# A change to a kernel

A Trainium2 kernel in raw Bass. Each change is traced through the code before it is run; then its result is given, and at the end why.

## The inputs

From the reference program:

~~~python
kernel_name = 'mk_adaln_d1_jaxref_r8_2b9e6b'
~~~

The reference program's inputs, by name, type and shape:

~~~text
L0_attn_x: float32 [16, 512, 128]
L0_attn_ln_g: float32 [128]
L0_attn_ln_b: float32 [128]
L0_attn_Wq: float32 [128, 1024]
L0_attn_Wk: float32 [128, 1024]
L0_attn_Wv: float32 [128, 1024]
L0_attn_Wo: float32 [1024, 128]
L0_ffn_w_gate: float32 [352, 128]
L0_ffn_w_up: float32 [352, 128]
L0_ffn_w_down: float32 [128, 352]
L0_c: float32 [16, 128]
L0_wmod: float32 [128, 768]
~~~

## The kernel

This version passes the check below. Parts that the changes do not touch are left out, as marked.

~~~python
from contextlib import ExitStack
import numpy as np
import concourse.bass as bass
from concourse import mybir
F32 = mybir.dt.float32
I32 = mybir.dt.int32
ALU = mybir.AluOpType
ACT = mybir.ActivationFunctionType
AX_X = mybir.AxisListType.X
P = 128
B = 16
NC = 4
D = 128
H = 16
HP = H // 2
DH = 64
R = 8
NMOD = 6
SA, CA, GA, SB, CB, GB = range(NMOD)
LN_EPS = 1e-5
RIDGE_EPS = 1e-4
DECAY = 0.9
SCALE = 0.125
FI = 352
QB = 16
NBF = D // QB
NBI = FI // QB
MIDS = (0.25, 0.75, 1.25, 1.75, 2.5, 3.5, 5.0)
STEPS = (0.5, 0.5, 0.5, 0.5, 1.0, 1.0, 2.0)
FI_CHUNKS = [(0, 128), (128, 128), (256, FI - 256)]
GB_N = 4
G = B // GB_N
T = GB_N * NC
HB = 32
KEPT = 8
BANK = 512
def wait_apart(eng, sem, count, passed):
    eng.wait_ge(sem, count)
    eng.sem_inc(passed, 1)
class Chain:
    def __init__(self, eng, sem):
        self.eng, self.sem, self.n, self.base = eng, sem, 0, 0
    def inc(self, ins):
        ins.then_inc(self.sem, 1)
        self.n += 1
        return self.n
    def wait(self, n=None):
        self.eng.wait_ge(self.sem, self.base + (self.n if n is None else n))
    def link(self, ins):
        self.inc(ins)
        self.wait()
def make_identity(nc, pool, ident, sem, count, value=1.0):
    nc.gpsimd.memset(ident, 0.0).then_inc(sem, 1)
    pool.wait_ge(sem, count + 1)
    nc.gpsimd.affine_select(out=ident, in_=ident, compare_op=ALU.not_equal, fill=value, base=0,
                            pattern=[[-1, ident.shape[1]]], channel_multiplier=1).then_inc(sem, 1)
def bcast(ap, dim, n):
    a = ap.unsqueeze(dim)
    shape = list(a.shape)
    shape[dim] = n
    return a.to_broadcast(shape)
def token_stats(nc, ch, x, raw, mv, done, passed):
    for t in range(NC):
        ch.inc(nc.vector.bn_stats(raw[:, t], x[:, t]))
    wait_apart(ch.eng, ch.sem, ch.base + ch.n, passed)
    for t in range(NC):
        last = nc.vector.bn_aggr(mv[:, t], raw[:, t:t + 1])
    last.then_inc(done, 1)
def rsqrt_on_pool(nc, pool, rstd, var, nhalf, sem, n):
    nc.gpsimd.tensor_scalar(rstd, var, LN_EPS, None, ALU.add).then_inc(sem, 1)
    pool.wait_ge(sem, n + 1)
    return nc.gpsimd.tensor_tensor(rstd, rstd, nhalf, ALU.pow)
class HiddenInput:
    SETS_LINKS = GB_N * NC + 1
# ... lines 75 to 91 left out
        self.ready, self.stored = sem("hidden_ready"), sem("hidden_stored")
    def load(self, sp, n, i, s_x1, s_mod):
        at = slice(n * GB_N, (n + 1) * GB_N)
        sp.dma_start(self.x[i], s_x1[at].rearrange("b p c d -> p b c d")).then_inc(self.loaded[i], 16)
        sp.dma_start(self.md[i], s_mod[at, SB:CB + 1, :].partition_broadcast(P)).then_inc(self.loaded[i], 16)
    def store(self, sp, n, i, count, s_h):
        sp.wait_ge(self.ready, count)
        sp.dma_start(s_h[n * GB_N:(n + 1) * GB_N].rearrange("b p c d -> p b c d"), self.x[i]).then_inc(self.stored, 16)
    def pool(self, pool, k):
        pool.wait_ge(self.stat_ok, GB_N * (k + 1))
        rsqrt_on_pool(self.nc, pool, self.rstd, self.mv[:, :, :, 1], self.nhalf, self.pool_chain, k).then_inc(self.rstd_ok, 1)
    def vector(self, dve, ch, k, i, passed):
        V, x, md = self.nc.vector, self.x[i], self.md[i]
# ... lines 105 to 116 left out
def front_pass(nc, x, ln_g, ln_b, c, wmod, s_mod, s_c, s_xnt, s_base):
    with ExitStack() as ctx:
        sb = lambda name, shape, dt=F32: ctx.enter_context(nc.sbuf_tensor("f_" + name, shape, dt))
        ps = lambda name, shape: ctx.enter_context(nc.psum_tensor("f_" + name, shape, F32))
        sem = lambda name: ctx.enter_context(nc.semaphore("f_" + name))
        ident = sb("ident", [P, P])
# ... lines 123 to 144 left out
        LOADS, STORES = 16 * GB_N, 16 * 3 * GB_N
        AHEAD, EVAC_AHEAD = 2 * GB_N, 2
        CONSTS = 16 * 4
        with nc.Block() as block:
            @block.sync
            def _(sp):
                def load_x(b, s, bb):
                    sp.dma_start(xs[s][:, bb], x[b].rearrange("(c p) d -> p c d", p=P)).then_inc(x_in[s], 16)
                def load_md(b, s, bb):
                    sp.dma_start(md[s][:, bb], s_mod[b, 0:3, :].partition_broadcast(P)).then_inc(md_in[s], 16)
# ... lines 155 to 164 left out
                def load(g, s):
                    for bb in range(GB_N):
                        b = g * GB_N + bb
                        sp.wait_ge(base_ok, b + 1)
                        load_x(b, s, bb)
                        load_md(b, s, bb)
                def store(g, s):
                    for bb in range(GB_N):
                        b = g * GB_N + bb
                        sp.wait_ge(evac_ok, b + 1 + EVAC_AHEAD)
                        sp.dma_start(s_xnt[b], xt[s][:, bb]).then_inc(saved[s], 16)
                        sp.dma_start(s_c[b], cm[s][:, bb]).then_inc(saved[s], 16)
                        sp.wait_ge(base_ok, b + 1 + AHEAD)
                        sp.dma_start(s_base[b], bs[s][:, bb]).then_inc(saved[s], 16)
# ... lines 179 to 190 left out
            def _(pool):
                make_identity(nc, pool, ident[:], ident_ok, 0)
                nc.gpsimd.memset(nhalf[:], -0.5).then_inc(pool_chain, 1)
                pool.wait_ge(pool_chain, 1)
                with pool.Fori(0, G) as g:
                    for k in range(2):
                        for bb in range(GB_N):
                            n = g * (2 * GB_N) + (k * GB_N + bb)
                            wait_apart(pool, stat_ok, n + 1, passed)
                            rsqrt_on_pool(nc, pool, rstd[k][:, bb], mv[k][:, bb, :, 1], nhalf[:], pool_chain,
                                          n + 1).then_inc(rstd_ok, 1)
            @block.scalar
            def _(act):
                act.wait_ge(const_in, CONSTS)
                nc.scalar.activation(c_act[:], c_sb[:], ACT.Silu).then_inc(c_silu, 1)
                act.wait_ge(c_turned, 1)
                nc.scalar.activation(c_t[:], p_ct[:], ACT.Copy).then_inc(c_t_ok, 1)
                act.wait_ge(mod_mm, 1)
                nc.scalar.activation(mod[:].rearrange("b (i m) d -> b i (m d)", i=2), p_m[:, :, 0:3 * D], ACT.Copy).then_inc(mod_raw, 1)
                with act.Fori(0, G // 2) as gg:
                    for s in range(2):
# ... lines 212 to 220 left out
                        for bb in range(GB_N):
                            act.wait_ge(mm_ok, g * (2 * GB_N) + (2 * bb + 1))
                            nc.scalar.activation(xt[s][:, bb], p_t[bb % 2][:], ACT.Copy)
                            act.wait_ge(mm_ok, g * (2 * GB_N) + (2 * bb + 2))
                            nc.scalar.activation(cm[s][:, bb], p_c[bb % 2][:], ACT.Copy).then_inc(evac_ok, 1)
            @block.tensor
            def _(pe):
                pe.wait_ge(ident_ok, 2)
                pe.wait_ge(c_silu, 1)
                nc.tensor.transpose(p_ct[:], c_act[:], ident[0:B, 0:B]).then_inc(c_turned, 1)
                pe.wait_ge(c_t_ok, 1)
                for i in range(2):
# ... lines 233 to 249 left out
            def _(dve):
# ... lines 251 to 262 left out
                ch.inc(nc.vector.tensor_scalar(mod[:, CA], mod[:, CA], 1.0, None, ALU.add))
                nc.vector.tensor_scalar(mod[:, CB], mod[:, CB], 1.0, None, ALU.add).then_inc(mod_ready, 1)
                first = ch.n
                per_group = GB_N * (2 * NC + 2 + 2)
                with dve.Fori(0, G // 2) as gg:
                    for s in range(2):
# ... lines 269 to 276 left out
                        for k in range(2):
# ... lines 278 to 281 left out
                            for bb in range(GB_N):
# ... lines 283 to 289 left out
                                else:
                                    ch.link(nc.vector.tensor_tensor(n_[:, bb], n_[:, bb], bcast(lng[:], 1, NC), ALU.mult))
                                    nc.vector.tensor_tensor(n_[:, bb], n_[:, bb], bcast(lnb[:], 1, NC), ALU.add).then_inc(xn_ok, 1)
                                    if bb == 0:
                                        dve.wait_ge(saved[s], gg * STORES + STORES)
# ... lines 295 to 298 left out
def fp4_blocks(nc, ch, jobs):
    last = {}
    def each(instruction, first=False):
        for k, job in enumerate(jobs):
            if not first:
                ch.wait(last[k])
            last[k] = ch.inc(instruction(*job[:5]))
    V = nc.vector
# ... lines 307 to 314 left out
    for k, (v, amax, scale, inv, step, done) in enumerate(jobs):
        ch.wait(last[k])
        V.tensor_tensor(v, v, bcast(scale, 2, QB), ALU.mult).then_inc(done, 1)
def fp4_weights(nc, ch, v, rows, nb, tmp):
    v3 = v[0:rows].rearrange("p (b k) -> p b k", k=QB)
    amax, scale, inv, mag, acc, t = (x[0:rows] for x in tmp)
    amax, scale, inv, err = amax[:, 0:nb], scale[:, 0:nb], inv[:, 0:nb], inv[:, 0:nb]
    mag, acc, t = (x[:, 0:nb * QB].rearrange("p (b k) -> p b k", k=QB) for x in (mag, acc, t))
    ch.link(nc.vector.tensor_reduce(amax, v3, op=ALU.max, axis=AX_X, apply_absolute_value=True))
# ... lines 324 to 339 left out
def ffn_pass(nc, s_wgu, s_wdn, s_mod, s_x1, s_h, out):
    with ExitStack() as ctx:
        sb = lambda name, shape, dt=F32: ctx.enter_context(nc.sbuf_tensor("m_" + name, shape, dt))
        ps = lambda name, shape: ctx.enter_context(nc.psum_tensor("m_" + name, shape, F32))
        sem = lambda name: ctx.enter_context(nc.semaphore("m_" + name))
        NW = len(FI_CHUNKS)
        ident = sb("ident", [P, P])
# ... lines 347 to 350 left out
        S = 4
# ... lines 352 to 368 left out
        p_y = ps("py", [P, NC, D])
# ... lines 370 to 375 left out
        AHEAD = 3
        LOOPS = (B - 1 - AHEAD) // S
        def batches(eng, step_):
            step_(0, 0)
            with eng.Fori(0, LOOPS) as k:
                for i in range(S):
                    step_(k * S + (i + 1), (i + 1) % S)
            for b in range(1 + LOOPS * S, B):
                step_(b, b % S)
        def exists(b, ahead):
            return not isinstance(b, int) or b + ahead < B
        with nc.Block() as block:
            @block.sync
            def _(sp):
                def load(b, s):
                    sp.dma_start(xs[s][:], s_x1[b]).then_inc(x_in[s], 16)
                    sp.dma_start(gb[s][:], s_mod[b, GB:GB + 1, :].partition_broadcast(P)).then_inc(x_in[s], 16)
                    sp.dma_start(hs[s][:], s_h[b]).then_inc(x_in[s], 16)
                def store(b, s):
                    sp.wait_ge(y_ok, b + 1)
                    sp.dma_start(out[b].rearrange("(c p) d -> p c d", p=P), ys[s % 2][:]).then_inc(saved[s % 2], 16)
# ... lines 397 to 404 left out
                def step_(b, s):
                    if not isinstance(b, int) or b >= 1:
                        store(b - 1, (s - 1) % S)
                    if exists(b, AHEAD):
                        load(b + AHEAD, (s + AHEAD) % S)
# ... lines 410 to 416 left out
            def _(pool):
                make_identity(nc, pool, ident[:], ident_ok, 0)
                nc.gpsimd.memset(nhalf[:], -0.5).then_inc(nhalf_ok, 1)
                pool.wait_ge(nhalf_ok, 1)
                hidden.pool(pool, 0)
            @block.scalar
            def _(act):
                def gate_up(b, s):
                    act.wait_ge(ht_mm, b + 1)
                    nc.scalar.activation(ht[s % 2][:], p_ht[:], ACT.Copy).then_inc(ht_ok, 1)
                    if not isinstance(b, int) or b >= 2:
                        act.wait_ge(hh_ok, b - 1)
                    for t in range(NC):
                        act.wait_ge(gate_mm, b * NC + (t + 1))
                        nc.scalar.activation(sg[s % 2][:, t], p_g[t % 2][:, 0:FI], ACT.Silu)
                        nc.scalar.activation(up[s % 2][:, t], p_u[t % 2][:, 0:FI], ACT.Copy).then_inc(up_ok, 1)
                def turned(b, s):
                    for k, (at, n) in enumerate(FI_CHUNKS):
                        act.wait_ge(hht_mm, b * NW + (k + 1))
                        nc.scalar.activation(hht[s % 2][0:n, k], p_hht[(NW * s + k) % 2][0:n], ACT.Copy).then_inc(hht_ok, 1)
                for i in range(2 * NW):
                    at, n = FI_CHUNKS[i % NW]
                    act.wait_ge(w_turned, i + 1)
                    nc.scalar.activation(w_gu[:, i // NW, at:at + n], p_g[i % 2][:, 0:n], ACT.Copy).then_inc(w_ok, 1)
                for k, (at, n) in enumerate(FI_CHUNKS):
                    act.wait_ge(w_turned, 2 * NW + k + 1)
                    nc.scalar.activation(w_dn[0:n, k], p_g[k % 2][0:n, 0:D], ACT.Copy).then_inc(w_ok, 1)
                gate_up(0, 0)
                gate_up(1, 1)
                def step_(b, s):
                    turned(b, s)
                    if exists(b, 2):
                        gate_up(b + 2, (s + 2) % S)
                batches(act, step_)
            @block.tensor
            def _(pe):
                pe.wait_ge(ident_ok, 2)
                pe.wait_ge(w_dma, 16 * (2 * NW + 1))
                for i in range(2 * NW):
                    n = FI_CHUNKS[i % NW][1]
                    if i >= 2:
                        pe.wait_ge(w_ok, i - 1)
                    nc.tensor.transpose(p_g[i % 2][:, 0:n], w_in[0:n, i], ident[0:n, 0:n]).then_inc(w_turned, 1)
                for k, (at, n) in enumerate(FI_CHUNKS):
                    pe.wait_ge(w_ok, 2 * NW + k - 1)
                    nc.tensor.transpose(p_g[k % 2][0:n, 0:D], w_in_down[:, at:at + n], ident[:]).then_inc(w_turned, 1)
                pe.wait_ge(w_ok, 3 * NW)
                def gate_up(b, s):
                    pe.wait_ge(x_in[s], (b - s) * (48 // S) + 48)
                    for t in range(NC):
                        last = nc.tensor.transpose(p_ht[:, t], hs[s][:, t], ident[:])
                    last.then_inc(ht_mm, 1)
                    pe.wait_ge(ht_ok, b + 1)
                    for t in range(NC):
                        if not isinstance(b, int) or b * NC + t >= 2:
                            pe.wait_ge(up_ok, b * NC + (t - 1))
                        nc.tensor.matmul(p_g[t % 2][:, 0:FI], ht[s % 2][:, t], w_gu[:, 0], start=True, stop=True)
                        nc.tensor.matmul(p_u[t % 2][:, 0:FI], ht[s % 2][:, t], w_gu[:, 1], start=True, stop=True).then_inc(gate_mm, 1)
                def down(b, s):
                    pe.wait_ge(hhq_ok, b + 1)
                    for k, (at, n) in enumerate(FI_CHUNKS):
                        if not isinstance(b, int) or b * NW + k >= 2:
                            pe.wait_ge(hht_ok, b * NW + (k - 1))
                        for t in range(NC):
                            last = nc.tensor.transpose(p_hht[(NW * s + k) % 2][0:n, t], hh[s % 2][:, t, at:at + n], ident[:])
                        last.then_inc(hht_mm, 1)
                    pe.wait_ge(hht_ok, b * NW + NW)
                    if not isinstance(b, int) or b >= 1:
                        pe.wait_ge(y_ok, b)
                    for t in range(NC):
                        for k, (at, n) in enumerate(FI_CHUNKS):
                            last = nc.tensor.matmul(p_y[:, t], hht[s % 2][0:n, k, t], w_dn[0:n, k], start=(k == 0), stop=(k == NW - 1))
                    last.then_inc(y_mm, 1)
                gate_up(0, 0)
                gate_up(1, 1)
                def step_(b, s):
                    down(b, s)
                    if exists(b, 2):
                        gate_up(b + 2, (s + 2) % S)
                batches(pe, step_)
            @block.vector
            def _(dve):
# ... lines 499 to 501 left out
                def finish(b, s):
                    dve.wait_ge(y_mm, b + 1)
                    dve.wait_ge(saved[s % 2], (b - s % 2) * 8 + 16)
                    ch.link(nc.vector.tensor_tensor(ys[s % 2][:], p_y[:], gb[s][:].to_broadcast([P, NC, D]), ALU.mult))
                    nc.vector.tensor_tensor(ys[s % 2][:], ys[s % 2][:], xs[s][:], ALU.add).then_inc(y_ok, 1)
                def combine(b, s):
                    dve.wait_ge(up_ok, b * NC + NC)
                    nc.vector.tensor_tensor(hh[s % 2][:], sg[s % 2][:], up[s % 2][:], ALU.mult).then_inc(hh_ok, 1)
                    dve.wait_ge(hh_ok, b + 1)
                    fp4_blocks(nc, ch, [(hh[s % 2][:].rearrange("p t (b k) -> p (t b) k", k=QB), *(x[:] for x in q_hh[:3]),
                                         q_hh[3][:].rearrange("p (b k) -> p b k", k=QB), hhq_ok)])
                STEP_LINKS = 8 + 1
                def step_(b, s):
                    combine(b, s)
                    if not isinstance(b, int) or b >= 1:
                        finish(b - 1, (s - 1) % S)
# ... lines 518 to 529 left out
NQ = T * HP
RING = 8
class Units:
    def __init__(self, eng, banks, filled, emptied, passed):
        self.eng, self.banks, self.filled, self.emptied, self.passed = eng, banks, filled, emptied, passed
        self.n, self.base = 0, 0
    def fill(self, k=1, apart=False):
        at = [self.banks[(self.n + i) % RING] for i in range(k)]
        self.n += k
        if not (isinstance(self.base, int) and self.n <= RING):
            if apart:
                wait_apart(self.eng, self.emptied, self.base + (self.n - RING), self.passed)
            else:
                self.eng.wait_ge(self.emptied, self.base + (self.n - RING))
        return at if k > 1 else at[0]
    def empty(self):
        bank = self.banks[self.n % RING]
        self.n += 1
        self.eng.wait_ge(self.filled, self.base + self.n)
        return bank
    def mark(self):
        return self.n
    def need(self, mark, apart=False):
        if apart:
            wait_apart(self.eng, self.emptied, self.base + mark, self.passed)
        else:
            self.eng.wait_ge(self.emptied, self.base + mark)
def attention_pass(nc, Wq, Wk, Wv, Wo, w_gate, w_up, w_down, s_mod, s_c, s_xnt, s_base, s_x1, s_wgu, s_wdn, s_h):
    with ExitStack() as ctx:
        sb = lambda name, shape, dt=F32: ctx.enter_context(nc.sbuf_tensor("a_" + name, shape, dt))
        sem = lambda name: ctx.enter_context(nc.semaphore("a_" + name))
        ident, decay = sb("ident", [P, P]), sb("decay", [P, P])
        wk, wv = sb("wk", [P, H, DH]), sb("wv", [P, H, DH])
        wvt, wqt = (sb(n, [P, HP, P]) for n in ("wvt", "wqt"))
        wo = sb("wo", [P, HP, D])
        gram = sb("gram", [P, NQ, DH])
        work = sb("work", [P, NQ, DH])
        pair = sb("pair", [P, NQ, DH])
        ck = [pair[:, 32 * i:32 * i + 32, :].rearrange("p (t h) c -> p t (h c)", t=2) for i in range(2)]
        blocks = sb("blocks", [P, 7, HB * HB])
        lead_blocks, zeros, schur_blocks = blocks[:, 0:3:2], blocks[:, 3:6:2], blocks[:, 4:7:2]
        by_rows = lambda x: x.rearrange("p b (r c) -> p b r c", c=HB)
        wkt = blocks[:, 1].rearrange("p (h m) -> p h m", m=P)
        piv = sb("piv", [P, 2])
        scaled = sb("scaled", [P, 2, HB])
        outer_all = sb("outer", [P, sum(2 * KEPT * (HB - a) for a in range(0, HB, KEPT))])
        outer, at = [], 0
        for a in range(0, HB, KEPT):
            n = 2 * KEPT * (HB - a)
            outer.append(outer_all[:, at:at + n].rearrange("p (s r c) -> p s r c", s=2, r=KEPT))
            at += n
        cg = [sb(f"cg{i}", [P, NC, D]) for i in range(2)]
        cc = sb("cc", [P, T, D])
        xa, xb, xc = (sb(n, [P, T, D]) for n in ("xa", "xb", "xc"))
        NW = len(FI_CHUNKS)
        w_rows, w_tmp = xb[:].rearrange("p t d -> p (t d)"), xc[:].rearrange("p t d -> p (t d)")
        ffn_w = [(w_rows[:, D * i:D * i + D], *FI_CHUNKS[i % NW]) for i in range(2 * NW)]
        ffn_wd = w_rows[:, 2 * NW * D:2 * NW * D + FI]
        fp4_tmp = [w_tmp[:, FI * i:FI * i + FI] for i in range(3)]
        fp4_tmp = [w_tmp[:, 3 * FI + NBI * i:3 * FI + NBI * i + NBI] for i in range(3)] + fp4_tmp
        ya, yb = (sb(n, [P, NQ, R]) for n in ("ya", "yb"))
        basis = sb("basis", [P, R, 2, DH])
        norm, dinv, dots = sb("norm", [P, 2]), sb("dinv", [P, 2, R]), sb("dots", [P, R, 2])
        wvec = sb("wvec", [P, 2, DH])
        prod = outer_all
        xnt = [sb(f"xnt{i}", [P, NC, D]) for i in range(2)]
        base_in, ga = sb("base_in", [P, NC, D]), sb("ga", [P, 1, D])
        nhalf = sb("nhalf", [P, GB_N, NC])
        banks = [ctx.enter_context(nc.psum_tensor(f"a_bank{i}", [P, BANK], F32)) for i in range(RING)]
        ident_ok, w_in, consts_ok = sem("ident_ok"), sem("w_in"), sem("consts_ok")
        filled, emptied, units_ok = sem("filled"), sem("emptied"), sem("units_ok")
        cg_in, cg_used = [sem(f"cg_in{i}") for i in range(2)], sem("cg_used")
# ... lines 602 to 617 left out
        gram_free, nhalf_ok = sem("gram_free"), sem("nhalf_ok")
        def rows(s, half):
            return slice(s * DH, s * DH + DH) if half is None else slice(s * DH + half * HB, s * DH + half * HB + HB)
        class Tensor:
            def __init__(self, pe):
                self.pe, self.u, self.at = pe, Units(pe, banks, filled, emptied, passed), {}
            def done(self, last):
                last.then_inc(filled, 1)
            def weights(self):
                self.pe.wait_ge(w_in, 16 * 4)
                for w in (wk, wv, None):
                    for half in range(2):
                        bank = self.u.fill()
                        for i in range(4):
                            hp = 4 * half + i
                            src = xa[:, hp, :] if w is None else w[:, 2 * hp:2 * hp + 2, :].rearrange("p h d -> p (h d)")
                            last = nc.tensor.transpose(bank[:, i * P:(i + 1) * P], src, ident[:])
                        self.done(last)
            def gram_stage(self, g):
                def load_and_scale(tp):
                    bb = tp // 2
                    if tp % 2 == 0:
                        self.pe.wait_ge(cg_in[bb % 2], (g * 2 + (bb // 2 + 1)) * 16)
                    for i in range(2):
                        for half in range(2):
                            bank = self.u.fill()
                            last = nc.tensor.matmul(bank[:], cg[bb % 2][:, 2 * (tp % 2) + i], wk[:, 8 * half:8 * half + 8, :].rearrange("p h d -> p (h d)"),
                                                    start=True, stop=True)
                            self.done(last)
                    self.at["ck", tp] = self.u.mark()
                def project(tp):
                    self.u.need(self.at["ck", tp])
                    for half in range(2):
                        bank = self.u.fill()
                        for i in range(4):
                            for s in range(2):
                                h = 2 * (4 * half + i) + s
                                last = nc.tensor.matmul(bank[rows(s, None), i * P:(i + 1) * P].rearrange("p (t c) -> p t c", t=2), wk[:, h, :],
                                                        ck[tp % 2][:, :, h * DH:(h + 1) * DH], start=True, stop=True)
                        self.done(last)
# ... lines 658 to 665 left out
            def cg_used(self):
                self.u.need(self.u.mark())
                self.pe.sem_inc(cg_used, 1)
            def grams_read(self):
                self.u.need(self.u.mark())
                self.pe.sem_inc(gram_free, 1)
            def to_problems(self, src, mark):
                self.u.need(mark)
                for jb in range(HB // 4):
                    bank = self.u.fill()
                    for i in range(4):
                        last = nc.tensor.transpose(bank[:, i * P:(i + 1) * P], src[:, :, 4 * jb + i], ident[:])
                    self.done(last)
            def from_problems(self, first):
                rows_ = blocks[:, first:first + 4].rearrange("p b (r c) -> p (b r) c", c=HB)
                for jb in range(HB // 4):
                    bank = self.u.fill()
                    for i in range(4):
                        last = nc.tensor.transpose(bank[:, i * P:(i + 1) * P],
                                                   rows_[:, :, 4 * jb + i], ident[:])
                    self.done(last)
            def lead_extract(self, g):
                self.to_problems(gram, self.at["gram"])
            def lead_return(self, g):
                self.pe.wait_ge(lead_out, g + 1)
                self.from_problems(0)
                self.at["lead"] = self.u.mark()
            def small(self, n, at, operands):
                two = self.u.fill(2, apart=True)
                for i in range(n):
                    for s in range(2):
                        stationary, moving = operands(s, i)
                        w = BANK // n
                        last = nc.tensor.matmul(two[s][at(s), i * w:(i + 1) * w], stationary, moving, start=True, stop=True)
                last.then_inc(filled, 2)
                return self.u.mark()
# ... lines 702 to 704 left out
                def t_units(k):
                    return self.small(16, lambda s: rows(s, 0), lambda s, i: (
                        work[rows(s, 0), 16 * k + i, HB:DH], gram[rows(s, 0), 16 * k + i, HB:DH]))
                def s_units(k):
                    self.u.need(marks[k], apart=True)
                    self.small(16, lambda s: rows(s, 0), lambda s, i: (
                        gram[rows(s, None), 16 * k + i, HB:DH], work[rows(s, None), 16 * k + i, 0:HB]))
# ... lines 712 to 720 left out
            def schur_return(self, g):
                self.pe.wait_ge(schur_out, g + 1)
                self.from_problems(3)
                self.at["sback"] = self.u.mark()
            def assemble(self, g):
                self.u.need(self.at["sback"], apart=True)
                def v_units(k):
                    return self.small(16, lambda s: rows(s, 1), lambda s, i: (
                        pair[rows(s, 1), 16 * k + i, HB:DH], work[rows(s, 1), 16 * k + i, HB:DH]))
                def n_units(k):
                    self.u.need(marks[k // 2], apart=True)
                    self.small(8, lambda s: rows(s, 0), lambda s, i: (
                        work[rows(s, None), 8 * k + i, HB:DH], pair[rows(s, None), 8 * k + i, :]))
                marks = [v_units(0)]
                for k in range(NQ // 16):
                    if k + 1 < NQ // 16:
                        marks.append(v_units(k + 1))
                    n_units(2 * k)
                    n_units(2 * k + 1)
            def moments(self, src, mark):
                if mark is not None:
                    self.u.need(mark)
                for tb in range(T // 4):
                    bank = self.u.fill()
                    for i in range(4):
                        t = 4 * tb + i
                        last = nc.tensor.matmul(bank[:, i * P:(i + 1) * P], cc[:, t], src(t), start=True, stop=True)
                    self.done(last)
                return self.u.mark()
            def down_to_heads(self, w, src, mark):
                self.u.need(mark)
                for half in range(2):
                    bank = self.u.fill()
                    for i in range(4):
                        for s in range(2):
                            h = 2 * (4 * half + i) + s
                            last = nc.tensor.matmul(bank[rows(s, None), i * P:(i + 1) * P].rearrange("p (t r) -> p t r", r=R), w[:, h, :],
                                                    src[:, :, h * R:(h + 1) * R], start=True, stop=True)
                    self.done(last)
                return self.u.mark()
            def up_to_model(self, w, src, mark):
                self.u.need(mark)
                for k in range(2):
                    two = self.u.fill(2)
                    for b in range(2):
                        for i in range(4):
                            hp = 4 * k + i
                            last = nc.tensor.matmul(two[b][:, i * P:(i + 1) * P].rearrange("p (t r) -> p t r", r=R), w[rows(b, None), hp, :],
                                                    src[rows(b, None)].rearrange("p (t h) r -> p t h r", h=HP)[:, :, hp, :],
                                                    start=True, stop=True)
                        self.done(last)
                return self.u.mark()
            def apply_inverse(self, src, mark, via):
                self.u.need(mark, apart=True)
                def products(k):
                    two = self.u.fill(2, apart=True)
                    for i in range(8):
                        for c in range(4):
                            for s in range(2):
                                q = 32 * k + 8 * c + i
                                last = nc.tensor.matmul(two[s][32 * c:32 * c + R, i * DH:(i + 1) * DH], src[rows(s, None), q, :],
                                                        pair[rows(s, None), q, :], start=True, stop=True)
                    last.then_inc(filled, 2)
                    return self.u.mark()
# ... lines 785 to 795 left out
            def subspace(self, g):
                self.pe.wait_ge(cc_in, (g + 1) * 16 * GB_N)
                m = self.moments(lambda t: wv[:, :, 0:R], None)
                m = self.down_to_heads(wk, xa, m)
                m = self.apply_inverse(ya, m, xb)
                m = self.up_to_model(wvt, yb, m)
                m = self.moments(lambda t: xa[:, t], m)
                m = self.down_to_heads(wk, xb, m)
                m = self.apply_inverse(ya, m, xa)
                self.u.need(m)
                self.turn(lambda r: yb[:, :, r])
            def turn(self, src):
                for rb in range(R // 4):
                    bank = self.u.fill()
                    for i in range(4):
                        last = nc.tensor.transpose(bank[:, i * P:(i + 1) * P], src(4 * rb + i), ident[:])
                    self.done(last)
                return self.u.mark()
            def output(self, g):
                self.pe.wait_ge(basis_out, 2 * g + 1)
# ... lines 816 to 829 left out
                for buf, mark in ((xc, mp), (xa, m)):
                    self.u.need(mark)
                    for tb in range(T // 4):
                        bank = self.u.fill()
                        for i in range(4):
                            last = nc.tensor.transpose(bank[:, i * P:(i + 1) * P], buf[:, 4 * tb + i], ident[:])
                        self.done(last)
                m = self.u.mark()
# ... lines 838 to 860 left out
        class Scalar:
            def __init__(self, act):
                self.act, self.u = act, Units(act, banks, filled, emptied, passed)
            def grams_read(self):
                pass
            def move(self, out, view, scale=1.0, part=slice(0, P), last=True):
                ins = nc.scalar.activation(out, view, ACT.Copy, scale=scale)
                if last:
                    ins.then_inc(emptied, 1)
            def flag(self, sem_):
                self.act.wait_ge(emptied, self.u.base + self.u.n)
                self.act.sem_inc(sem_, 1)
            def weights(self):
                for dst in (wkt, wvt, wqt):
                    for half in range(2):
                        bank = self.u.empty()
                        self.move(dst[:, 4 * half:4 * half + 4], bank[:].rearrange("p (h m) -> p h m", m=P))
            def gram_stage(self, g):
                def ck_units(tp):
                    for i in range(2):
                        for half in range(2):
                            bank = self.u.empty()
                            self.move(ck[tp % 2][:, i, BANK * half:BANK * half + BANK], bank[:])
                def g_units(tp):
                    for half in range(2):
                        bank = self.u.empty()
                        self.move(gram[:].rearrange("p (t h) c -> p h t c", h=HP)[:, 4 * half:4 * half + 4, 2 * tp:2 * tp + 2],
                                  bank[:].rearrange("p (h t c) -> p h t c", t=2, c=DH))
# ... lines 889 to 893 left out
            def to_problems(self, block_, done):
                for jb in range(HB // 4):
                    bank = self.u.empty()
                    self.move(by_rows(block_)[:, :, 4 * jb:4 * jb + 4, :].rearrange("p s j i -> p j s i"),
                              bank[:].rearrange("p (j s h i) -> p j s h i", j=4, s=2, h=2)[:, :, :, 0])
                self.flag(done)
            def from_problems(self, dst):
                for jb in range(HB // 4):
                    bank = self.u.empty()
                    self.move(dst[:, :, HB + 4 * jb:HB + 4 * jb + 4], bank[:].rearrange("p (j q) -> p q j", j=4))
            def lead_extract(self, g):
                self.to_problems(lead_blocks, lead_in)
            def lead_return(self, g):
                self.from_problems(work)
            def small(self, n, k, dst, half):
                for s in range(2):
                    bank, at = self.u.empty(), rows(s, half)
                    self.move(dst(slice(n * k, n * k + n), at), bank[at, :].rearrange("p (q c) -> p q c", q=n))
            def schur(self, g):
                for k in range(NQ // 16):
                    if k == 0:
                        self.small(16, 0, lambda q, at: work[at, q, 0:HB], 0)
                    if k + 1 < NQ // 16:
                        self.small(16, k + 1, lambda q, at: work[at, q, 0:HB], 0)
                    self.small(16, k, lambda q, at: work[at, q, 0:HB], 0)
                self.to_problems(schur_blocks, schur_in)
                for k in range(NQ // 16):
                    self.small(16, k, lambda q, at: work[at, q, HB:DH], 1)
            def schur_return(self, g):
                self.from_problems(pair)
            def assemble(self, g):
                for s in range(2):
                    nc.scalar.activation(pair[rows(s, 0), :, 0:HB], bcast(ident[rows(s, 0), rows(s, 0)], 1, NQ), ACT.Copy)
                v = lambda k: self.small(16, k, lambda q, at: pair[at, q, 0:HB], 1)
                v(0)
                for k in range(NQ // 16):
                    if k + 1 < NQ // 16:
                        v(k + 1)
                    for half in range(2):
                        self.small(8, 2 * k + half, lambda q, at: pair[at, q, :], 0)
            def tiles(self, dst):
                for tb in range(T // 4):
                    bank = self.u.empty()
                    self.move(dst[:, 4 * tb:4 * tb + 4], bank[:].rearrange("p (t d) -> p t d", d=D))
            def heads(self, dst):
                for half in range(2):
                    bank = self.u.empty()
                    self.move(dst[:].rearrange("p (t h) r -> p h t r", h=HP)[:, 4 * half:4 * half + 4], bank[:].rearrange("p (h t r) -> p h t r", h=4, r=R))
            def model(self, dst, scale=1.0):
                for k in range(2):
                    for b in range(2):
                        bank = self.u.empty()
                        self.move(dst[:].rearrange("p t (h s r) -> p s h t r", s=2, r=R)[:, b, 4 * k:4 * k + 4],
                                  bank[:].rearrange("p (h t r) -> p h t r", h=4, r=R), scale)
            def inverse(self, dst, via):
                def products(k):
                    for s in range(2):
                        bank = self.u.empty()
                        self.move(via[:, 8 * (k % 2):8 * (k % 2) + 8, s * DH:(s + 1) * DH], bank[:].rearrange("p (i d) -> p i d", d=DH))
                products(0)
                for k in range(NQ // 32):
                    if k + 1 < NQ // 32:
                        products(k + 1)
                    for half in range(2):
                        bank = self.u.empty()
                        self.move(dst[:, 32 * k:32 * k + 32].rearrange("p (c i) r -> p i c r", c=4)[:, 4 * half:4 * half + 4],
                                  bank[:].rearrange("p (i c z) -> p i c z", i=4, c=4)[:, :, :, 0:R])
            def turned(self, dst):
                for rb in range(R // 4):
                    bank = self.u.empty()
                    self.move(dst[:, :, 4 * rb:4 * rb + 4], bank[:].rearrange("p (r q) -> p q r", r=4))
# ... lines 965 to 997 left out
        BODY = None
        def walk(e, g, first, last):
            if not last:
                e.gram_stage(g + 1)
                e.lead_extract(g + 1)
            e.schur_return(g)
            e.assemble(g)
            e.subspace(g)
            if not last:
                e.lead_return(g + 1)
                e.schur(g + 1)
            e.output(g)
# ... lines 1010 to 1024 left out
        UNITS = 280
        LINKS = 1010
        with nc.Block() as block:
            @block.sync
            def _(sp):
# ... lines 1030 to 1033 left out
                def load_c(g, which):
                    for bb in which:
                        sp.wait_ge(cg_used, g * GB_N + bb + 1)
                        sp.dma_start(cg[bb % 2][:], s_c[g * GB_N + bb]).then_inc(cg_in[bb % 2], 16)
                def load_cc(g):
                    sp.wait_ge(cc_used, g + 1)
                    for bb in range(GB_N):
                        sp.dma_start(cc[:, NC * bb:NC * bb + NC], s_c[g * GB_N + bb]).then_inc(cc_in, 16)
# ... lines 1042 to 1054 left out
                def load_xnt(g, bb):
                    sp.wait_ge(xnt_used, g * GB_N + bb + 1)
                    sp.dma_start(xnt[bb % 2][:], s_xnt[g * GB_N + bb]).then_inc(xnt_in[bb % 2], 16)
                def store(g, bb):
                    sp.wait_ge(x1_ok, g * GB_N + bb + 2)
                    sp.dma_start(s_x1[g * GB_N + bb], xc[:, NC * bb:NC * bb + NC]).then_inc(saved, 16)
# ... lines 1061 to 1067 left out
                sp.wait_ge(ffn_w_ok, 1)
                for i, (buf, at, n) in enumerate(ffn_w):
                    sp.dma_start(s_wgu[i // NW, at:at + n, :], buf[0:n]).then_inc(ffn_w_saved, 16)
                sp.dma_start(s_wdn, ffn_wd).then_inc(ffn_w_saved, 16)
# ... lines 1072 to 1093 left out
            def _(pool):
                make_identity(nc, pool, ident[:], ident_ok, 0)
                make_identity(nc, pool, decay[:], ident_ok, 2, DECAY)
                pool.wait_ge(ident_ok, 4)
# ... lines 1098 to 1100 left out
                def combine(g):
                    for bb in range(GB_N):
                        b, y = g * GB_N + bb, xc[:, NC * bb:NC * bb + NC]
                        pool.wait_ge(y_out, b + 1)
                        pool.wait_ge(base_ok, b * 32 + 32)
                        nc.gpsimd.tensor_tensor(y, y, ga[:].to_broadcast([P, NC, D]), ALU.mult).then_inc(pool_chain, 1)
                        pool.wait_ge(pool_chain, b + 1)
                        nc.gpsimd.tensor_tensor(y, y, base_in[:], ALU.add).then_inc(x1_ok, 1)
                with pool.Fori(0, G - 1) as g:
                    combine(g)
                for n in range(G - 1):
                    hidden.pool(pool, n)
                combine(G - 1)
            @block.scalar
            def _(act):
                run(act, Scalar(act))
            @block.tensor
            def _(pe):
                pe.wait_ge(consts_ok, 1)
                run(pe, Tensor(pe))
            @block.vector
            def _(dve):
                ch = Chain(dve, dve_chain)
                V = nc.vector
                dve.sem_inc(x1_ok, 1)
                dve.sem_inc(xnt_used, 2)
                dve.sem_inc(saved, 16 * GB_N)
                dve.sem_inc(cg_used, 2)
                dve.sem_inc(cc_used, 1)
                def invert(block_, done):
                    m = by_rows(block_)
                    diagonal = block_[:, :, 0:HB * HB:HB + 1]
                    ch.link(V.tensor_scalar(diagonal, diagonal, RIDGE_EPS, None, ALU.add))
                    for j in range(HB):
                        low = j - j % KEPT
                        ch.inc(V.reciprocal(piv[:], m[:, :, j, j]))
                        if j:
                            write_back(m, j - 1)
                        ch.wait()
                        if low:
                            ch.inc(V.tensor_tensor(scaled[:, :, 0:low], m[:, :, 0:low, j], bcast(piv[:], 2, low), ALU.mult))
                        ch.link(V.tensor_tensor(scaled[:, :, low:HB], m[:, :, j, low:HB], bcast(piv[:], 2, HB - low), ALU.mult))
                        strips = [low] + [a for a in range(0, HB, KEPT) if a != low]
                        made = {}
                        for a in strips:
                            factor = m[:, :, a:a + KEPT, j] if a < low else m[:, :, j, a:a + KEPT]
                            made[a] = ch.inc(V.tensor_tensor(outer[a // KEPT], bcast(factor, 3, HB - a), bcast(scaled[:, :, a:HB], 2, KEPT), ALU.mult))
                        for a in strips[1:] + strips[:1]:
                            ch.wait(made[strips[-1]] if a == low else made[a])
                            strip = m[:, :, a:a + KEPT, a:HB]
                            made[a] = ch.inc(V.tensor_tensor(strip, strip, outer[a // KEPT], ALU.subtract))
                        ch.link(V.tensor_scalar(scaled[:, :, j], piv[:], -1.0, None, ALU.mult))
                    write_back(m, HB - 1)
                    ch.wait()
                    for a in range(KEPT, HB, KEPT):
                        last = V.tensor_copy(m[:, :, a:a + KEPT, 0:a], m[:, :, 0:a, a:a + KEPT].rearrange("p s r c -> p s c r"))
                    last.then_inc(done, 1)
                def write_back(m, j):
                    low = j - j % KEPT
                    ch.inc(V.tensor_copy(m[:, :, j, low:HB], scaled[:, :, low:HB]))
                    if j:
                        ch.inc(V.tensor_copy(m[:, :, 0:j, j], scaled[:, :, 0:j]))
                    if j + 1 < low + KEPT:
                        ch.inc(V.tensor_copy(m[:, :, j + 1:low + KEPT, j], scaled[:, :, j + 1:low + KEPT]))
                def lead(g):
                    dve.wait_ge(lead_in, g + 1)
                    invert(lead_blocks, lead_out)
                def schur(g):
                    dve.wait_ge(schur_in, g + 1)
                    invert(schur_blocks, schur_out)
                def orthogonalise(g):
                    dve.wait_ge(basis_in, g + 1)
                    for k in range(R):
                        u = basis[:, k]
                        sq = prod[:, 0:2 * DH].rearrange("p (s d) -> p s d", s=2)
                        ch.link(V.tensor_tensor(sq, u, u, ALU.mult))
                        ch.link(V.tensor_reduce(norm[:], sq, op=ALU.add, axis=AX_X))
                        ch.link(V.tensor_scalar(norm[:], norm[:], 1e-30, None, ALU.max))
                        ch.link(V.reciprocal(dinv[:, :, k], norm[:]))
                        n = R - 1 - k
                        if n:
                            rest = basis[:, k + 1:]
                            pr = prod[:, 0:n * 2 * DH].rearrange("p (n s d) -> p n s d", s=2, d=DH)
                            ch.link(V.tensor_tensor(wvec[:], u, bcast(dinv[:, :, k], 2, DH), ALU.mult))
                            ch.link(V.tensor_tensor(pr.rearrange("p n s d -> p n (s d)"), rest.rearrange("p n s d -> p n (s d)"),
                                                    bcast(wvec[:].rearrange("p s d -> p (s d)"), 1, n), ALU.mult))
                            ch.link(V.tensor_reduce(dots[:, 0:n], pr, op=ALU.add, axis=AX_X))
                            for s in range(2):
                                ch.inc(V.tensor_tensor(pr[:, :, s], bcast(dots[:, 0:n, s], 2, DH), bcast(u[:, s], 1, n), ALU.mult))
                            ch.wait()
                            ch.link(V.tensor_tensor(rest, rest, pr, ALU.subtract))
                    dve.sem_inc(basis_out, 1)
                    dve.wait_ge(basis_used, g + 1)
                    for s in range(2):
                        last = V.tensor_tensor(basis[:, :, s], basis[:, :, s], bcast(dinv[:, s], 2, DH), ALU.mult)
                    last.then_inc(basis_out, 1)
                V.memset(zeros, 0.0)
                dve.wait_ge(ident_ok, 2)
                for s in range(2):
                    last = V.tensor_copy(work[rows(s, 1), :, 0:HB], bcast(ident[rows(s, 1), rows(s, 1)], 1, NQ))
                last.then_inc(units_ok, 1)
                dve.wait_ge(ffn_w_in, 16 * (2 * NW + 1))
# ... lines 1203 to 1210 left out
                with dve.Fori(0, G - 1) as g:
# ... lines 1212 to 1214 left out
                    orthogonalise(g)
                    made = ch.n - first
                assert made == LINKS, made
                ch.base, ch.n = (G - 1) * LINKS, first
                schur(G - 1)
# ... lines 1220 to 1222 left out
def build(nc, x, ln_g, ln_b, Wq, Wk, Wv, Wo, w_gate, w_up, w_down, c, wmod, out):
    scratch = lambda name, shape: nc.dram_tensor(name, shape, F32).ap()
    s_mod = scratch("s_mod", (B, NMOD, D))
    s_c, s_xnt, s_base, s_x1 = (scratch(n, (B, P, NC, D)) for n in ("s_c", "s_xnt", "s_base", "s_x1"))
    s_h = scratch("s_h", (B, P, NC, D))
    s_wgu, s_wdn = scratch("s_wgu", (2, FI, D)), scratch("s_wdn", (D, FI))
    front_pass(nc, x, ln_g, ln_b, c, wmod, s_mod, s_c, s_xnt, s_base)
    attention_pass(nc, Wq, Wk, Wv, Wo, w_gate, w_up, w_down, s_mod, s_c, s_xnt, s_base, s_x1, s_wgu, s_wdn, s_h)
    ffn_pass(nc, s_wgu, s_wdn, s_mod, s_x1, s_h, out)
_INS = ["L0_attn_x", "L0_attn_ln_g", "L0_attn_ln_b", "L0_attn_Wq", "L0_attn_Wk", "L0_attn_Wv", "L0_attn_Wo",
        "L0_ffn_w_gate", "L0_ffn_w_up", "L0_ffn_w_down", "L0_c", "L0_wmod"]
def kernel(**inputs):
# ... lines 1235 to 1238 left out
    for name in _INS:
        a = np.ascontiguousarray(inputs[name])
        arrays[f"in_{name}"] = a
        args.append(nc.dram_tensor(f"in_{name}", a.shape, mybir.dt.from_np(a.dtype), kind="ExternalInput").ap())
    out = nc.dram_tensor("out_x", (B, NC * P, D), F32, kind="ExternalOutput").ap()
    build(nc, *args, out)
    r = run_bass_kernel_spmd(nc, [arrays], core_ids=[0])
    return r.results[0]["out_x"]
~~~

## The check

Each version is built for the chip and then run in the instruction-level simulator with its race detector on. The run must end, and the outputs must be finite and agree with the reference within bounds. A version can fail by a data race, a semaphore race, a deadlock, NaN or inf, wrong values, a read of memory that it has not written, or a refusal by the build. The simulator fills memory that was never written with NaN and refuses most reads of bytes that still belong to an earlier tile.

## Change 1, to the kernel above

~~~diff
--- before.py
+++ after.py
@@ -571,7 +571,7 @@
         by_rows = lambda x: x.rearrange("p b (r c) -> p b r c", c=HB)
         wkt = blocks[:, 1].rearrange("p (h m) -> p h m", m=P)
         piv = sb("piv", [P, 2])
-        scaled = sb("scaled", [P, 2, HB])
+        scaled_rows = [sb(f"scaled{i}", [P, 2, HB]) for i in range(2)]
         outer_all = sb("outer", [P, sum(2 * KEPT * (HB - a) for a in range(0, HB, KEPT))])
         outer, at = [], 0
         for a in range(0, HB, KEPT):
@@ -1131,37 +1131,56 @@
                     m = by_rows(block_)
                     diagonal = block_[:, :, 0:HB * HB:HB + 1]
                     ch.link(V.tensor_scalar(diagonal, diagonal, RIDGE_EPS, None, ALU.add))
+                    settled = ch.n
                     for j in range(HB):
                         low = j - j % KEPT
-                        ch.inc(V.reciprocal(piv[:], m[:, :, j, j]))
+                        scaled = scaled_rows[j % 2]
+                        ch.wait(settled)
+                        pivot = ch.inc(V.reciprocal(piv[:], m[:, :, j, j]))
                         if j:
-                            write_back(m, j - 1)
-                        ch.wait()
+                            below = write_below(m, j - 1)
+                            write_row(m, j - 1)
+                            pivot = max(pivot, below)
+                        ch.wait(pivot)
                         if low:
                             ch.inc(V.tensor_tensor(scaled[:, :, 0:low], m[:, :, 0:low, j], bcast(piv[:], 2, low), ALU.mult))
-                        ch.link(V.tensor_tensor(scaled[:, :, low:HB], m[:, :, j, low:HB], bcast(piv[:], 2, HB - low), ALU.mult))
-                        strips = [low] + [a for a in range(0, HB, KEPT) if a != low]
+                        ready = ch.inc(V.tensor_tensor(scaled[:, :, low:HB], m[:, :, j, low:HB], bcast(piv[:], 2, HB - low), ALU.mult))
+                        if j:
+                            ch.wait(differences)
+                            write_above(m, j - 1)
+                        ch.wait(ready)
+                        strips = [low] + sorted((a for a in range(0, HB, KEPT) if a != low), key=lambda a: (a < low, a))
                         made = {}
                         for a in strips:
                             factor = m[:, :, a:a + KEPT, j] if a < low else m[:, :, j, a:a + KEPT]
                             made[a] = ch.inc(V.tensor_tensor(outer[a // KEPT], bcast(factor, 3, HB - a), bcast(scaled[:, :, a:HB], 2, KEPT), ALU.mult))
-                        for a in strips[1:] + strips[:1]:
-                            ch.wait(made[strips[-1]] if a == low else made[a])
+                        products = ch.n
+                        for n, a in enumerate([strips[1], low] + strips[2:]):
+                            ch.wait(products if a == low else made[a])
                             strip = m[:, :, a:a + KEPT, a:HB]
-                            made[a] = ch.inc(V.tensor_tensor(strip, strip, outer[a // KEPT], ALU.subtract))
-                        ch.link(V.tensor_scalar(scaled[:, :, j], piv[:], -1.0, None, ALU.mult))
-                    write_back(m, HB - 1)
+                            differences = ch.inc(V.tensor_tensor(strip, strip, outer[a // KEPT], ALU.subtract))
+                            if n == 1:
+                                settled = ch.inc(V.tensor_scalar(scaled[:, :, j], piv[:], -1.0, None, ALU.mult))
+                    ch.wait(settled)
+                    write_below(m, HB - 1)
+                    write_row(m, HB - 1)
+                    ch.wait(differences)
+                    write_above(m, HB - 1)
                     ch.wait()
                     for a in range(KEPT, HB, KEPT):
                         last = V.tensor_copy(m[:, :, a:a + KEPT, 0:a], m[:, :, 0:a, a:a + KEPT].rearrange("p s r c -> p s c r"))
                     last.then_inc(done, 1)
-                def write_back(m, j):
-                    low = j - j % KEPT
-                    ch.inc(V.tensor_copy(m[:, :, j, low:HB], scaled[:, :, low:HB]))
-                    if j:
-                        ch.inc(V.tensor_copy(m[:, :, 0:j, j], scaled[:, :, 0:j]))
+                def write_row(m, j):
+                    low, scaled = j - j % KEPT, scaled_rows[j % 2]
+                    return ch.inc(V.tensor_copy(m[:, :, j, low:HB], scaled[:, :, low:HB]))
+                def write_below(m, j):
+                    low, scaled = j - j % KEPT, scaled_rows[j % 2]
                     if j + 1 < low + KEPT:
                         ch.inc(V.tensor_copy(m[:, :, j + 1:low + KEPT, j], scaled[:, :, j + 1:low + KEPT]))
+                    return ch.n
+                def write_above(m, j):
+                    if j:
+                        ch.inc(V.tensor_copy(m[:, :, 0:j, j], scaled_rows[j % 2][:, :, 0:j]))
                 def lead(g):
                     dve.wait_ge(lead_in, g + 1)
                     invert(lead_blocks, lead_out)
~~~

### Trace

1. The hunks in order.
 - Allocation: `scaled` [P, 2, HB] becomes `scaled_rows`, two tensors of that shape. This adds 256 bytes per partition.
 - `invert` head: `settled = ch.n`. Each trip picks `scaled_rows[j % 2]` and waits for `settled` before the reciprocal.
 - `write_back(m, j - 1)` becomes `write_below`, then `write_row`, then `ch.wait(pivot)` in place of the full `ch.wait()`.
 - `write_above(m, j - 1)` moves after the scaled row, behind `ch.wait(differences)`.
 - `strips` gets a new order, the subtract loop a new order, and `settled` is taken at `n == 1`.
 - Tail: the write-backs for row 31 are split. Three helpers replace `write_back`.
 - Touched: `blocks` through `m`, `piv`, `scaled_rows`, `outer`, and semaphore `dve_chain`.

2. Names and operands. `scaled` is bound in `invert` before use and again inside `write_row` and `write_below`. `differences` is first read under `if j:`, after trip 0 bound it. Each buffer is filled before it is read: `[low:HB]` always, and `[0:low]` only when `low` is nonzero. At `low` = 0 the `[low:HB]` write covers all 32 columns. The operands are the same SBUF fp32 views as before, so they stay legal for VectorE.

3. Chain count. Old trip: reciprocal, up to three copies, one or two scalings, four products, four differences, one negation. The new trip issues the same set, with the same conditions on the copies: the row always, above `if j`, below `if j + 1 < low + KEPT`. The tail is the old `write_back(m, HB - 1)` split up. The total is unchanged, so `assert made == LINKS, made` is unaffected.

4. Meaning of a wait. `ch.wait(n)` becomes `wait_ge(sem, base + n)`. Every increment in this chain is by one from the same strict-FIFO VectorE queue, so reaching n covers the first n chained instructions and says nothing about n+1. No wait names a number that has not been issued before it, so nothing blocks for ever here.

5. Does `settled` cover the next pivot? At j=0, strips are [0, 8, 16, 24] and the differences run 8, 0, 16, 24; the negation follows strip 0. At j=7 the order is the same, and row 8 lies in strip 8, already counted. At j=8..15, strips are [8, 16, 24, 0] and the differences run 16, 8, 24, 0; rows of strip 8 and row 16 are counted. At j=24..31, strips are [24, 0, 8, 16] and the order 0, 24, 8, 16 counts strip 24. The reciprocal's read of `m[:, :, j, j]` is therefore ordered on every trip, and the previous negation's read of `piv` is done too.

6. Do the strips still pending at `settled` collide with the early copies? At j=9, differences 24 and 0 may be in flight. `write_below(m, 8)` writes rows 9..15 of column 8 and `write_row(m, 8)` writes row 8; strip 0 covers rows 0..7 and strip 24 rows 24..31. They are disjoint. Product reads of row 8 ended earlier, since the difference on `low` waits for `products`.

7. Is `m[:, :, 0:low, j]` ready with respect to strip 0's difference? The reciprocal is issued after all four differences, so its count in `ch.wait(pivot)` is above theirs. This closes for the differences at j=9 and j=17 alike.

8. Which copies does `ch.wait(pivot)` leave out? `below = write_below(m, j - 1)` returns `ch.n` before `write_row` is issued, so the row copy's count is one above `pivot`. The following instructions must therefore not touch row j-1.
 - j=1..7: `low` is 0, so there is no low scaling. The scaling reads row j; row j-1 is not read. Clean.
 - j=9: the low scaling reads rows 0..7 of column 9. `write_row(m, 8)` writes row 8. Disjoint.
 - j=8: `write_below(m, 7)` tests 8 < 8, issues nothing and returns the reciprocal's count. `write_row(m, 7)` has `low` = 0 and copies `scaled_rows[1][:, :, 0:32]` into row 7, columns 0..31. After `ch.wait(pivot)`, which is met by the reciprocal, comes `V.tensor_tensor(scaled[:, :, 0:low], m[:, :, 0:low, j], ...)` with `low` = 8: rows 0..7 of column 8. Element (7, 8) belongs to both.

9. Does anything else stand between those two at j=8? The row copy is the chain instruction directly before the low scaling; the only wait between them is `ch.wait(pivot)`, whose count precedes the copy. `ch.wait(differences)` and `ch.wait(ready)` come after the read. Issue order does not serve: the Trainium skill's VectorE page states that the DRAIN between two Vector instructions does not make a same-engine read-after-write safe. The old full `ch.wait()` counted the row copy. The pair is unordered at j=8, and likewise at j=16 (row 15, column 16) and j=24 (row 23, column 24), in every `invert` call.

10. `write_above(m, j - 1)` writes rows 0..j-2 of column j-1. It follows `differences`, and the products overlapping it read column j or row j, so no element is shared. The next differences on those elements wait for product counts above its own. `outer` is rewritten after `ch.wait(ready)`, which covers the old differences.

11. Alternating buffers: trip j overwrites the buffer that trip j-2 filled. Its last reader, `write_above(m, j - 2)`, was issued in trip j-1 before products whose counts were waited for. In the tail, row 31 columns 24..31 do not meet pending strips 8 and 16, and the full `ch.wait()` precedes the mirror copies.

12. Weighing. The left-out parts of `schur` and `run` do not enter: the pair lies inside printed `invert`. Values executed in program order would come out right, so the first failure is the missing ordering itself. The first block boundary of the first lead inversion, j=8, has `write_row(m, 7)` writing element (7, 8) and the low scaling reading it with no wait on the writer. The forecast is a data race on `blocks`.

Verdict before the run: it fails with a data race (chance of passing: 6 in 100).

### Result

The version failed with a data race.

~~~text
RaceCondition: Single-core race (core 0)
READ(a_blocks) without proper synchronization with prior op WRITE(a_blocks) which is DVE instruction #614, but this READ is only synchronized with DVE instructions through #613.
Prior Instruction I-10221 : DVE TensorCopy out=[dt.float32@a_blocks_set+224:[[7168, 128], [2048, 2], [1, 32]]] in=[dt.float32@a_scaled1_set:[[64, 128], [1, 64]]]  update:S[a_dve_chain]++1
Current Instruction I-10223 : DVE TensorTensor wait:S[a_dve_chain]>=214 out=[dt.float32@a_scaled0_set:[[64, 128], [32, 2], [1, 8]]] in=[dt.float32@a_blocks_set+8:[[7168, 128], [2048, 2], [32, 8]], dt.float32@a_piv_set:[[2, 128], [1, 2], [0, 8]]] op=AluOpType.mult  update:S[a_dve_chain]++1
~~~

## Trying a fix

Steps 8 and 9 found this at j=8: I-10221 is `write_row(m, 7)`, offset 224 = 7*32, and I-10223 is the low scaling, offset 8 with 8 rows at step 32. Its wait, 214, stops at DVE #613, one short of copy #614. The repair counts the row copy when `j == low`, which also covers j=16 and 24.

~~~diff
--- before.py
+++ after.py
@@ -1140,6 +1140,6 @@
                         if j:
                             below = write_below(m, j - 1)
-                            write_row(m, j - 1)
-                            pivot = max(pivot, below)
+                            row = write_row(m, j - 1)
+                            pivot = max(pivot, row if j == low else below)
                         ch.wait(pivot)
                         if low:
~~~

At j=8, 16 and 24 `ch.wait(pivot)` now names the row copy, so the low scaling reads element (j-1, j) after it. Elsewhere the low scaling stays above row j-1 and the other scaling reads row j, so the shorter wait holds. The copy is issued before the wait, no increment is added, and LINKS and space stay the same. The late column copies, pending strips, alternating buffers and tail recount as ordered. A small risk of a hidden second race remains. Chance of passing: 93 in 100.

The patched version passed the check.

The run confirms that with the row copy counted at j = 8, 16 and 24 the checker finds no race and the outputs agree; the patched version was not run on a chip. The patch cures the fault. At those three trips it gives up only the overlap between the row copy and the scalings after it. The shorter wait at other j, the late `write_above` and both buffers stay, and no other printed place needs mending.

## Why change 1 failed

The deciding rule is on the Trainium skill's VectorE page: queue order and the DRAIN do not make a same-engine read-after-write safe. In the check a wait or an explicit drain has to. Before the change the full `ch.wait()` counted the row copy.

A chip may be exposed too: the page measured a `tensor_copy` that read a stale tail of the tile the op before it had just written. This pair on a chip is not run.

The trace in hindsight. Steps 8 and 9 decide the case and hold. The message confirms the pair and the count gap of one. Its base offsets lack the 4096 of the Schur blocks, so the run stopped in the lead inversion. The failing run stopped before j = 16 and j = 24, which follow from the same arithmetic. The patched version keeps the new `strips` order, `settled` and the late `write_above`, and its pass supports steps 5, 6, 10 and 11 as far as the checker goes. The finding does not rest on left-out lines.

To carry over. When a full chain wait is narrowed to a chosen count, list every instruction that the old wait counted and the new one does not. Compare what each writes with what the instructions after the wait read or write, and what each reads with what they write, most of all at block boundaries such as j = 8, where a guarded copy vanishes and the read range grows.
